# A change to a kernel

A Trainium2 kernel in raw Bass. Each change is traced through the code before it is run; then its result is given, and at the end why.

## The inputs

From the reference program:

~~~python
kernel_name = 'mk_gps_d1_gnn_r8_370fe0'
~~~

The reference program's inputs, by name, type and shape:

~~~text
x: float32 [6250, 256]
src: int32 [106250]
dst: int32 [106250]
L0_gnn_W1: float32 [256, 512]
L0_gnn_attn_l1: float32 [8, 64]
L0_gnn_attn_r1: float32 [8, 64]
L0_gnn_W2: float32 [512, 256]
L0_gnn_attn_l2: float32 [1, 256]
L0_gnn_attn_r2: float32 [1, 256]
L0_mix_Wq: float32 [256, 256]
L0_mix_Wkv: float32 [512, 256]
L0_mix_Wproj: float32 [256, 256]
L0_mix_bproj: float32 [256]
L0_ffn_Wr: float32 [256, 8]
L0_ffn_br: float32 [8]
L0_ffn_W1: float32 [8, 256, 256]
L0_ffn_b1: float32 [8, 256]
L0_ffn_g1: float32 [8, 256]
L0_ffn_be1: float32 [8, 256]
L0_ffn_m1: float32 [8, 256]
L0_ffn_v1: float32 [8, 256]
L0_ffn_W2: float32 [8, 256, 256]
L0_ffn_b2: float32 [8, 256]
L0_ffn_g2: float32 [8, 256]
L0_ffn_be2: float32 [8, 256]
L0_ffn_m2: float32 [8, 256]
L0_ffn_v2: float32 [8, 256]
L0_ffn_Wo: float32 [8, 256, 256]
L0_ffn_bo: float32 [8, 256]
~~~

## The kernel

This version passes the check below. Parts that the changes do not touch are left out, as marked.

~~~python
import concourse.bass as bass
from concourse import mybir
from contextlib import ExitStack
F32 = mybir.dt.float32
BF16 = mybir.dt.bfloat16
I32 = mybir.dt.int32
ALU = mybir.AluOpType
ACT = mybir.ActivationFunctionType
AX = mybir.AxisListType
P = 128
NODES = 6250
D = 256
NB = 49
NP = NB * P
EDGES = 106250
G = 17
# ... lines 17 to 25 left out
GB = 7
GN = GB * P // 2
assert P * T >= EDGES and NP >= NODES and NB % GB == 0
class Layer:
    def __init__(self, name, heads, width, act_heads):
        self.name, self.heads, self.width = name, heads, width
        self.dim = width // heads
        self.table = width + 8
        self.row = width + 2 * heads
        self.den = width
        self.max = width + heads
        self.act_heads = act_heads
L1 = Layer("l1", 8, 512, 5)
L2 = Layer("l2", 1, 256, 1)
def wait(eng, sem, value):
    if not isinstance(value, int) or value > 0:
        eng.wait_ge(sem, value)
def sweep(eng, body, first=None):
    body(0, 0, 0)
    body(1, 1, 0)
    with eng.Fori(1, NB // 2, 1) as t:
        body(t * 2, 0, t)
        body(t * 2 + 1, 1, t)
    body(NB - 1, 0, NB // 2)
# ... lines 50 to 55 stand in the diff
        self.passed = passed
    def __call__(self, ins):
        ins.then_inc(self.sem, 1)
        self.n += 1
        return ins
    def done(self):
        self.eng.wait_ge(self.sem, self.base + self.n)
    def block(self, n, per):
        self.base, self.n, self.per = n * per, 0, per
    def end(self):
        assert self.n == self.per, (self.n, self.per)
def broad(ap, n):
    return ap.unsqueeze(len(ap.shape)).to_broadcast([*ap.shape, n])
class Scope:
    def __init__(self, nc, tag):
        self.nc, self.tag, self.stack, self.held = nc, tag, ExitStack(), []
# ... lines 72 to 80 left out
    def sb(self, name, shape, dt=F32):
        return self.stack.enter_context(self.nc.sbuf_tensor(f"{self.tag}_{name}", shape, dt))
    def ps(self, name, shape, dt=F32):
        return self.stack.enter_context(self.nc.psum_tensor(f"{self.tag}_{name}", shape, dt))
    def sem(self, name):
        self.held.append(self.nc.alloc_semaphore(f"{self.tag}_{name}"))
        return self.held[-1]
    def sems(self, name, n=2):
        return [self.sem(f"{name}{i}") for i in range(n)]
    def block(self):
        return self.stack.enter_context(self.nc.Block())
def node_pass(nc, a, k):
    with Scope(nc, "na") as s:
# ... lines 94 to 103 left out
        lo_i = s.sb("lo_i", [P, T], I32)
        hi = s.sb("hi", [P, T])
# ... lines 106 to 112 stand in the diff
        sd = s.sb("sd", [P, NB])
        rstd = s.sb("rstd", [P, NB])
        xn = s.sb("xn", [P, 2, D])
        xt = s.sb("xt", [P, 2, 2, P])
        frow = s.sb("frow", [P, 2, L1.table])
# ... lines 118 to 122 left out
        qexp = s.sb("qexp", [P, 2, D])
# ... lines 124 to 126 left out
        p_q = s.ps("p_q", [P, 512])
# ... lines 128 to 130 left out
        loaded, edges_in = s.sem("loaded"), s.sem("edges_in")
        iota_made, step = s.sem("iota_made"), s.sem("step")
        const_ready, wlr_ready = s.sem("const_ready"), s.sem("wlr_ready")
        x_in = s.sems("x_in", GB)
        passed, mv_ready, rstd_ready = s.sem("passed"), s.sem("mv_ready"), s.sem("rstd_ready")
        xn_ready, t_ready, xt_ready = s.sem("xn_ready"), s.sem("t_ready"), s.sem("xt_ready")
        proj_ready, q_ready = s.sem("proj_ready"), s.sem("q_ready")
        row_copied, row_out = s.sem("row_copied"), s.sems("row_out")
        kmin_ready, kexp_ready, kv_ready = s.sem("kmin_ready"), s.sem("kexp_ready"), s.sem("kv_ready")
        qmin_ready, qexp_ready, q_kept = s.sem("qmin_ready"), s.sem("qexp_ready"), s.sem("q_kept")
# ... lines 141 to 143 left out
        block = s.block()
        @block.sync
        def _(sp):
            for i in range(GB):
                n = i * GB
                sp.dma_start(x[:, n:n + GB, :], a["x"][n * P:(n + GB) * P, :].rearrange("(n p) d -> p n d", p=P)
                             ).then_inc(x_in[i], 16)
            sp.dma_start(k.dst[:, :], a["dst"]).then_inc(edges_in, 16)
            sp.dma_start(k.src[:, :], a["src"]).then_inc(edges_in, 16)
            sp.dma_start(w1[:, :, :], a["w1"].rearrange("(k p) n -> p k n", p=P)).then_inc(loaded, 16)
            sp.dma_start(wkv[:, :, :], a["wkv"].rearrange("(k p) n -> p k n", p=P)).then_inc(loaded, 16)
            sp.dma_start(wq[:, :, :], a["wq"].rearrange("(k p) n -> p k n", p=P)).then_inc(loaded, 16)
            sp.dma_start(alr[:, 0, :], a["al1"].to_broadcast([P, 512])).then_inc(loaded, 16)
            sp.dma_start(alr[:, 1, :], a["ar1"].to_broadcast([P, 512])).then_inc(loaded, 16)
            sp.wait_ge(blanked, 1)
            starts = a["starts"].rearrange("(p c t) h -> p c (t h)", p=P, c=GB)
# ... lines 160 to 165 stand in the diff
            nc.gpsimd.iota(iop_i[:, :], [[0, 1]], base=0, channel_multiplier=1).then_inc(iota_made, 1)
            nc.gpsimd.memset(blank[:, :], 0.0).then_inc(blanked, 1)
        @block.vector
        def _(dve):
            c = Steps(dve, step, passed)
# ... lines 171 to 183 left out
            dve.wait_ge(loaded, 5 * 16)
# ... lines 185 to 206 left out
            def norm(n, b):
                wait(dve, t_ready, n - 1)
                nc.vector.tensor_scalar(xn[:, b, :], x[:, bass.ds(n, 1), :].rearrange("p a d -> p (a d)"),
                                        mv[:, bass.ds(n, 1), 0:1].rearrange("p a d -> p (a d)"),
                                        rstd[:, bass.ds(n, 1)], ALU.subtract, ALU.mult).then_inc(xn_ready, 1)
            norm(0, 0)
            def vec(n, b, use):
# ... lines 214 to 228 left out
                nc.vector.tensor_scalar(qmin[:, b, :], p_q[:, 0:D], 0.0, None, ALU.min).then_inc(qmin_ready, 1)
                nc.vector.tensor_copy(vext[:, b, :, 0:P], p_kv[b][:, D:2 * D].rearrange("p (m v) -> p m v", m=2))
                wait(dve, row_out[b], use * 16)
                nc.vector.tensor_copy(frow[:, b, 512:520], p_q[:, D:D + 8])
                nc.vector.tensor_copy(k.er[:, bass.ds(n, 1), :].rearrange("p a h -> p (a h)"),
                                      p_q[:, D + 8:D + 16]).then_inc(lr_copied, 1)
                dve.wait_ge(kexp_ready, n + 1)
# ... lines 236 to 244 stand in the diff
            c(nc.vector.memset(k.cbd[:, :, :], 0.0))
            c(nc.vector.memset(k.kbd[:, :, :], 0.0))
            c.done()
            for m in range(2):
                at = m * (P + 1)
                for h in range(P // MH):
                    r = slice(h * MH, (h + 1) * MH)
                    nc.vector.tensor_copy(k.cbd[r, m, r], p_c[r, at + h * MH:at + (h + 1) * MH])
                    c(nc.vector.tensor_copy(k.kbd[r, m, r], p_c[r, at + P:at + P + 1].to_broadcast([MH, MH])))
# ... lines 254 to 256 left out
        def _(act):
            act.wait_ge(mv_ready, 1)
            nc.scalar.activation(sd[:, :], rstd[:, :], ACT.Sqrt).then_inc(rstd_ready, 1)
            def sca(n, b, use):
                act.wait_ge(t_ready, n + 1)
                wait(act, proj_ready, n - 1)
                nc.scalar.copy(xt[:, b, :, :], p_t[b][:, 0:D].rearrange("p (m v) -> p m v", m=2)).then_inc(xt_ready, 1)
                act.wait_ge(kmin_ready, n + 1)
                nc.scalar.activation(kexp[:, b, :], kmin[:, b, :], ACT.Exp).then_inc(kexp_ready, 1)
                act.wait_ge(qmin_ready, n + 1)
                nc.scalar.activation(qexp[:, b, :], qmin[:, b, :], ACT.Exp).then_inc(qexp_ready, 1)
                wait(act, row_out[b], use * 16)
                nc.scalar.copy(frow[:, b, 0:512], p_f[b][:, :]).then_inc(row_copied, 1)
                act.wait_ge(row_copied, n + 1)
                act.wait_ge(lr_copied, n + 1)
                act.dma_start(a["table1"][bass.ds(n * P, P), :], frow[:, b, :]).then_inc(row_out[b], 16)
# ... lines 273 to 278 left out
        def _(pe):
# ... lines 280 to 285 left out
            def products(n, b):
# ... lines 287 to 318 left out
            pe.wait_ge(loaded, 5 * 16)
            nc.tensor.matmul(p_acc[:, 0:CW + P], zero[:, 0:P], zero[:, :], start=True, stop=False, skip_group_check=True)
            transposes(0, 0)
            def mat(n, b, use):
                if not (isinstance(n, int) and n == NB - 1):
                    transposes(n + 1, 1 - b)
                products(n, b)
                count(n, b)
                if not (isinstance(n, int) and n == 0):
                    context(n - 1, 1 - b)
            sweep(pe, mat)
# ... lines 330 to 332 left out
def scatter_starts(nc, a, k, pool, done):
    for n in range(NB):
        nc.gpsimd.indirect_dma_start(
# ... lines 336 to 345 stand in the diff
        ones = s.sb("ones", [P, P])
        below = s.sb("below", [NB, NB])
        cum = s.sb("cum", [NB, P])
        lead = s.sb("lead", [NB, 1])
        place = s.sb("place", [NB, 3, P])
# ... lines 351 to 385 stand in the diff
            scatter_starts(nc, a, k, pool, scattered)
        @block.vector
        def _(dve):
            c = Steps(dve, step)
            nc.vector.memset(nxt[:, :], -1).then_inc(nxt_set, 1)
# ... lines 391 to 393 left out
            c(nc.vector.tensor_tensor_scan(cum[:, :], ones[0:NB, :], k.hist[:, :], 0.0, ALU.mult, ALU.add))
# ... lines 395 to 400 left out
            nc.vector.tensor_scalar(own_row[:, :], k.ident[:, :], own[:, 0:1], None, ALU.mult).then_inc(sum_asked, 1)
            dve.wait_ge(nxt_in, 16)
# ... lines 403 to 430 left out
            c(nc.vector.tensor_tensor(cross[:, :], cross[:, :], k.has[:, :], ALU.mult))
            c(nc.vector.tensor_scalar(strip[:, 0, :], strip[:, 0, :], -float(P), None, ALU.add))
            c.done()
# ... lines 434 to 457 stand in the diff
            nc.tensor.matmul(p_s[:, 0:P], ones[:, :], own_row[:, :], start=True, stop=True)
            nc.tensor.matmul(p_s[0:NB, P:P + 1], below[:, :], cum[:, P - 1:P], start=True, stop=True).then_inc(summed, 1)
            pe.wait_ge(turn_asked, 1)
# ... lines 461 to 484 stand in the diff
    table, er_table, sums, tails = a["table" + i_], a["er" + i_], a["sums" + i_], a["tails" + i_]
    G1 = G + 1
    with Scope(nc, "e" + i_) as s:
# ... lines 488 to 490 left out
        rows = s.sb("rows", [P, 2, G, L.table])
# ... lines 492 to 509 left out
        sc = s.sb("sc", [P, 2, H])
# ... lines 511 to 514 left out
        p_t = s.ps("p_t", [P, 512])
        p_d = s.ps("p_d", [P, 512])
        er_in, er0_in, step, er_ready = s.sem("er_in"), s.sem("er0_in"), s.sem("step"), s.sem("er_ready")
        idx_ready, rows_in = s.sem("idx_ready"), s.sems("rows_in")
        passed, passed_sp, d_ready, wr_ready = s.sem("passed"), s.sem("passed_sp"), s.sem("d_ready"), s.sem("wr_ready")
        scaled, summed = s.sem("scaled"), s.sem("summed")
        dm_ready, den_ready = s.sems("dm_ready"), s.sem("den_ready")
        stored = s.sems("stored")
        max_asked, max_spread = s.sem("max_asked"), s.sem("max_spread")
# ... lines 524 to 540 stand in the diff
            sp.wait_ge(tail_out, 32)
            sp.wait_ge(stored[0], 16 * NB)
            sp.wait_ge(stored[1], 16 * NB)
        @block.gpsimd
        def _(pool):
            nc.gpsimd.indirect_dma_start(out=er0[:, :], out_offset=None, in_=er_table,
                                         in_offset=bass.IndirectOffsetOnAxis(ap=k.dst[:, 0:1], axis=0)).then_inc(er0_in, 16)
            def gather(n, b, use):
                wait(pool, summed, (n - 1) * G)
                nc.gpsimd.sem_inc(passed)
                nc.gpsimd.tensor_copy(idx[:, b, :], k.src[:, bass.ds(n * G, G)]).then_inc(idx_ready, 1)
                pool.wait_ge(idx_ready, n + 1)
                nc.gpsimd.sem_inc(passed)
                for g in range(G):
                    nc.gpsimd.indirect_dma_start(out=rows[:, b, g, :], out_offset=None, in_=table,
                                                 in_offset=bass.IndirectOffsetOnAxis(ap=idx[:, b, g:g + 1], axis=0)
                                                 ).then_inc(rows_in[b], 16)
            sweep(pool, gather)
        @block.vector
        def _(dve):
# ... lines 561 to 582 left out
            def batch(n, b, use):
# ... lines 584 to 604 left out
                nc.vector.tensor_tensor(d[:, :, 1:G1], eext[:, :, 1:G1], mext[:, b, :, 1:G1], ALU.subtract).then_inc(d_ready, 1)
# ... lines 606 to 609 left out
                wait(dve, stored[0], n * 16)
# ... lines 611 to 619 left out
                c(nc.vector.tensor_tensor(wr[:, b, :, 0:1], wr[:, b, :, 0:1], dext[:, 1 - b, :, G:G1], ALU.mult))
                dve.wait_ge(scaled, n * G + 1)
                nc.vector.tensor_tensor(ring[:, 0, 0, 0:W], ring[:, 0, 0, 0:W], rows[:, b, 0, 0:W], ALU.add).then_inc(summed, 1)
                c.done()
                nc.vector.tensor_tensor_scan(dext[:, b, :, :].rearrange(flat), kext[:, :, :].rearrange(flat),
                                             wr[:, b, :, :].rearrange(flat), 0.0, ALU.mult, ALU.add).then_inc(den_ready, 1)
                for i, (c0, c1) in enumerate(HALVES):
# ... lines 627 to 632 stand in the diff
                        nc.vector.scalar_tensor_tensor(ring[:, i, j - c0, 0:W], prev, kext[:, 0, j + 1:j + 2],
                                                       rows[:, b, j, 0:W], ALU.mult, ALU.add).then_inc(summed, 1)
                c.end()
            sweep(dve, batch)
            c.base, c.n = NB * per + start, 0
# ... lines 638 to 640 left out
            c(nc.vector.tensor_scalar(om[:, :], k.open[:, :], -1.0, BIG, ALU.add, ALU.mult))
# ... lines 642 to 654 left out
            nc.vector.tensor_tensor(sc[:, 0, :], mm[:, :], gm[:, :], ALU.subtract).then_inc(exp_asked, 1)
# ... lines 656 to 664 left out
            nc.vector.tensor_copy(tl[:, L.max:R], gm[:, :]).then_inc(tail_ready, 1)
        @block.scalar
        def _(act):
            def weights(n, b, use):
                act.wait_ge(d_ready, n + 1)
                wait(act, summed, (n - 1) * G)
                nc.scalar.activation(wr[:, b, :, :].rearrange("p h j -> p (h j)"),
                                     d[:, :, :].rearrange("p h j -> p (h j)"), ACT.Exp).then_inc(wr_ready, 1)
                act.wait_ge(wr_ready, n + 1)
                for i, (c0, c1) in enumerate(HALVES):
                    for j in range(c0, c1):
                        for h in range(AH):
                            at = slice(h * dim, (h + 1) * dim)
# ... lines 678 to 681 left out
                    wait(act, stored[i], n * 16)
                    nc.scalar.copy(ring[:, i, 0:c1 - c0, W:W + H], dext[:, b, :, 1 + c0:1 + c1].rearrange("p h j -> p j h"))
                    nc.scalar.copy(ring[:, i, 0:c1 - c0, L.max:R],
                                   mext[:, b, :, 1 + c0:1 + c1].rearrange("p h j -> p j h")).then_inc(dm_ready[i], 1)
            act.wait_ge(er_ready, 1)
            sweep(act, weights)
            act.wait_ge(exp_asked, 1)
# ... lines 689 to 694 stand in the diff
                last = nc.tensor.matmul(p_m[i][:, 0:w], ones[:, :], diag[:, 4 * i:min(4 * i + 4, H), :].rearrange("p h v -> p (h v)"),
# ... lines 696 to 700 left out
def join_maxima(nc, c, L, rows, m, d):
    c(nc.vector.tensor_tensor(m, rows[:, 0, L.max:L.row], rows[:, 1, L.max:L.row], ALU.max))
    c.done()
    return nc.vector.tensor_tensor(d, rows[:, :, L.max:L.row], m.unsqueeze(1).to_broadcast([P, 2, L.heads]), ALU.subtract)
JOIN_STEPS = 7
def join_sums(nc, c, L, rows, s, q, rec, has, out):
    H, W = L.heads, L.width
# ... lines 708 to 717 left out
    for i in range(2):
        v = rows[:, i, 0:W].rearrange("p (h e) -> p h e", h=H)
        c(nc.vector.tensor_tensor(v, v, broad(q[:, i, :], L.dim), ALU.mult))
    c.done()
    return nc.vector.tensor_tensor(out, rows[:, 0, 0:W], rows[:, 1, 0:W], ALU.add)
def hidden_pass(nc, a, k):
    L = L1
    with Scope(nc, "hi") as s:
        w2 = s.sb("w2", [P, 4, D])
# ... lines 727 to 738 stand in the diff
        ex = s.sb("ex", [P, 2, 512])
        hid = s.sb("hid", [P, 2, 512])
        ht = s.sb("ht", [P, 2, 4, P])
        frow = s.sb("frow", [P, 2, L2.table])
# ... lines 743 to 749 stand in the diff
        scattered, step1, step2 = s.sem("scattered"), s.sem("step1"), s.sem("step2")
        block = s.block()
        @block.sync
        def _(sp):
            sp.dma_start(w2[:, :, :], a["w2"].rearrange("(k p) n -> p k n", p=P)).then_inc(loaded, 16)
            sp.dma_start(alr[:, 0, :], a["al2"].to_broadcast([P, D])).then_inc(loaded, 16)
            sp.dma_start(alr[:, 1, :], a["ar2"].to_broadcast([P, D])).then_inc(loaded, 16)
        def scatter(pool, n):
            pool.wait_ge(er_kept, n + 1)
            nc.gpsimd.indirect_dma_start(
                out=a["starts"], out_offset=bass.IndirectOffsetOnAxis(ap=k.first[:, n:n + 1], axis=0),
                in_=k.er[:, n, :], in_offset=None, bounds_check=P * T - 1, oob_is_err=False).then_inc(scattered, 16)
# ... lines 762 to 776 stand in the diff
        def _(dve):
            c, c1, c2 = Steps(dve, step), Steps(dve, step1), Steps(dve, step2)
            c(nc.vector.memset(wlr[:, :, :], 0.0))
            c.done()
            dve.wait_ge(loaded, 48)
            for lr in range(2):
                c(nc.vector.tensor_tensor(prod[:, :, :], w2[:, :, :], alr[:, lr:lr + 1, :].to_broadcast([P, 4, D]), ALU.mult))
                c.done()
# ... lines 785 to 822 stand in the diff
                nc.scalar.copy(ht[:, b, :, :].rearrange("p k v -> p (k v)"), p_t[b][:, :]).then_inc(ht_ready, 1)
                act.wait_ge(f_ready, n + 1)
                wait(act, row_out[b], use * 16)
                nc.scalar.copy(frow[:, b, :], p_f[b][:, 0:L2.table]).then_inc(row_copied, 1)
                nc.scalar.copy(k.er[:, bass.ds(n, 1), :].rearrange("p a h -> p (a h)"),
# ... lines 828 to 845 stand in the diff
            act.wait_ge(er_out, 16)
            act.wait_ge(row_out[0], 16 * (NB // 2 + 1))
            act.wait_ge(row_out[1], 16 * (NB // 2))
        @block.tensor
        def _(pe):
            pe.wait_ge(loaded, 48)
            pe.wait_ge(wlr_ready, 1)
            def mat(n, b, use):
                pe.wait_ge(hid_ready, n + 1)
                wait(pe, ht_ready, n - 1)
                for kt in range(4):
                    last = nc.tensor.transpose(p_t[b][:, kt * P:(kt + 1) * P], hid[:, b, kt * P:(kt + 1) * P], k.ident[:, :])
                last.then_inc(t_ready, 1)
                pe.wait_ge(ht_ready, n + 1)
                wait(pe, er_kept, n - 1)
                for kt in range(4):
                    nc.tensor.matmul(p_f[b][:, 0:D], ht[:, b, kt, :], w2[:, kt, :], start=kt == 0, stop=kt == 3)
                for kt in range(4):
                    last = nc.tensor.matmul(p_f[b][:, D:D + 16], ht[:, b, kt, :], wlr[:, kt, :], start=kt == 0, stop=kt == 3)
                last.then_inc(f_ready, 1)
            sweep(pe, mat)
def final_pass(nc, a, k):
    L = L2
    GR = NB // GB
    FILLS = 9 * 4
    with Scope(nc, "fi") as s:
# ... lines 872 to 878 left out
        rows = s.sb("rows", [P, GB, 2, L.row])
        m = s.sb("m", [P, GB, 1])
        d = s.sb("d", [P, GB, 2, 1])
        sc = s.sb("sc", [P, GB, 2, 1])
        q = s.sb("q", [P, GB, 2, 1])
        rec = s.sb("rec", [P, GB, 1])
        agg = s.sb("agg", [P, GB, D])
        res = s.sb("res", [P, GB, D])
# ... lines 887 to 904 left out
        p_t = [s.ps(f"p_t{i}", [P, 512]) for i in range(2)]
        loaded, bn_in, step, bn_ready = s.sem("loaded"), s.sem("bn_in"), s.sem("step"), s.sem("bn_ready")
        sd_asked, sd_done, passed = s.sem("sd_asked"), s.sem("sd_done"), s.sem("passed")
        rows_in, res_in, joined = s.sems("rows_in", GB), s.sem("res_in"), s.sem("joined")
        d_ready, sc_ready, x_ready = s.sem("d_ready"), s.sem("sc_ready"), s.sem("x_ready")
        xn_ready, t_ready, xt_ready = s.sem("xn_ready"), s.sem("t_ready"), s.sem("xt_ready")
        gate_ready, lg_ready, lge_ready = s.sem("gate_ready"), s.sem("lg_ready"), s.sem("lge_ready")
        w_ready, wt_turned, wt_ready = s.sem("w_ready"), s.sem("wt_turned"), s.sem("wt_ready")
# ... lines 913 to 926 stand in the diff
                sp.dma_start(res[:, :, :], a["res"][bass.ds(g * (GB * P), GB * P), :].rearrange("(n p) d -> p n d", p=P)
                             ).then_inc(res_in, 16)
            def first():
                load(0, 0, 0)
                for i, name in enumerate(("b1", "g1", "be1", "m1", "v1", "b2", "g2", "be2", "m2", "v2")):
                    sp.dma_start(bn[:, i, :], a[name].rearrange("p e k -> p (e k)")).then_inc(bn_in, 16)
                for i, name in enumerate(("f1", "f2", "fo")):
                    sp.dma_start(wf[i][:, :, :, :], a[name].rearrange("e (k p) n -> p e k n", p=P)).then_inc(loaded, 16)
                sp.dma_start(wr[:, :, :], a["wr"].rearrange("(k p) n -> p k n", p=P)).then_inc(loaded, 16)
                sp.dma_start(br[:, :], a["br"].to_broadcast([P, E])).then_inc(loaded, 16)
                sp.dma_start(bo[:, :], a["bo"]).then_inc(loaded, 16)
            def main(g, b, use, more):
                if more:
                    wait_apart(sp, nc.sync, x_ready, g + 1, passed)
                    load(g + 1, 1 - b, use + b)
                wait_apart(sp, nc.sync, y_added, (g + 1) * FILLS, passed)
                sp.dma_start(a["out"][bass.ds(g * (GB * P), GB * P), :].rearrange("(n p) d -> p n d", p=P),
                             y[:, b, :, :]).then_inc(y_out[b], 16)
            groups(sp, first, main)
            sp.wait_ge(y_out[0], 16 * (GR // 2 + 1))
            sp.wait_ge(y_out[1], 16 * (GR // 2))
# ... lines 948 to 956 left out
        def _(dve):
# ... lines 958 to 978 left out
            def maxima(g):
                for i in range(GB):
                    dve.wait_ge(rows_in[i], g * 32 + 32)
                    join_maxima(nc, c, L, rows[:, i, :, :], m[:, i, :], d[:, i, :, :]).then_inc(d_ready, 1)
            def sums(g, b, use, blocks):
# ... lines 984 to 1044 left out
            def first():
                prepare(0)
                maxima(0)
                sums(0, 0, 0, range(GB))
                spread(0)
                norm(0, 0)
                gate_logits(0)
                gate_weights(0, 0)
                assert c.n == PER, c.n
            def main(g, b, use, more):
# ... lines 1055 to 1072 left out
        def _(act):
# ... lines 1074 to 1076 left out
            def exponents(g):
                for i in range(GB):
                    act.wait_ge(d_ready, g * GB + (i + 1))
                    wait(act, joined, g * GB + (i + 1 - GB))
                    nc.scalar.activation(sc[:, i, :, :], d[:, i, :, :], ACT.Exp).then_inc(sc_ready, 1)
# ... lines 1082 to 1106 left out
            def first():
                exponents(0)
                root(0)
                turned(0, 0)
                gates(0)
                weights(0, 0)
            def main(g, b, use, more):
# ... lines 1114 to 1130 left out
        def _(pe):
# ... lines 1132 to 1183 left out
            def first():
                transposes(0, 0)
                gate(0, 0)
                turn_weights(0, 0)
            def main(g, b, use, more):
                outputs(g, b, -1)
                layer(g, b, 0, 0)
                for e in range(E):
                    layer(g, b, e, 1)
                    if more and e == 6:
                        transposes(g + 1, 1 - b)
                    if more and e == 7:
                        gate(g + 1, 1 - b)
                    if e < E - 1:
                        layer(g, b, e + 1, 0)
                    outputs(g, b, e)
                if more:
                    turn_weights(g + 1, 1 - b)
            groups(pe, first, main)
def gps_kernel(nc, a):
    with Scope(nc, "k") as k:
# ... lines 1205 to 1213 left out
        k.first = k.sb("first", [P, NB], I32)
        k.last = k.sb("last", [P, NB], I32)
        k.tail = k.sb("tail", [P, NB], I32)
# ... lines 1217 to 1235 stand in the diff
def kernel(**inputs):
    import numpy as np
# ... lines 1238 to 1270 left out
~~~

## The check

Each version is built for the chip and then run in the instruction-level simulator with its race detector on. The run must end, and the outputs must be finite and agree with the reference within bounds. A version can fail by a data race, a semaphore race, a deadlock, NaN or inf, wrong values, a read of memory that it has not written, or a refusal by the build. The simulator fills memory that was never written with NaN and refuses most reads of bytes that still belong to an earlier tile.

## Change 1, to the kernel above

~~~diff
--- before.py
+++ after.py
@@ -50,6 +50,15 @@
 def wait_apart(eng, own, sem, value, passed):
     eng.wait_ge(sem, value)
     own.sem_inc(passed)
+def groups(eng, first, main):
+    last = NB // GB - 1
+    first()
+    main(0, 0, 0, True)
+    with eng.Fori(0, (last - 2) // 2, 1) as t:
+        main(t * 2 + 1, 1, t, True)
+        main(t * 2 + 2, 0, t + 1, True)
+    main(last - 1, 1, (last - 1) // 2, True)
+    main(last, 0, last // 2, False)
 class Steps:
     def __init__(self, eng, sem, passed=None):
         self.eng, self.sem, self.base, self.n = eng, sem, 0, 0
@@ -106,7 +115,9 @@
         lo = s.sb("lo", [P, T])
         oneh = s.sb("oneh", [P, 2, G, NB], BF16)
         onel = s.sb("onel", [P, 2, G, P], BF16)
-        x = k.x
+        x = s.sb("x", [P, NB, D])
+        qt = s.sb("qt", [P, 2, D])
+        q_out, passed_sp = s.sems("q_out"), s.sem("passed_sp")
         blank = s.sb("blank", [P, T // GB * 8])
         stats = s.sb("stats", [P, NB, 6])
         mv = s.sb("mv", [P, NB, 2])
@@ -160,6 +171,12 @@
             for i in range(GB):
                 sp.dma_start(starts[:, i, :], blank[:, :]).then_inc(blank_out, 16)
             sp.wait_ge(blank_out, 16 * GB)
+            def keep_queries(n, b, use):
+                wait_apart(sp, nc.sync, q_kept, n + 1, passed_sp)
+                sp.dma_start(a["qt"][bass.ds(n * P, P), :], qt[:, b, :]).then_inc(q_out[b], 16)
+            sweep(sp, keep_queries)
+            sp.wait_ge(q_out[0], 16 * (NB // 2 + 1))
+            sp.wait_ge(q_out[1], 16 * (NB // 2))
         @block.gpsimd
         def _(pool):
             nc.gpsimd.iota(io_i[:, :], [[1, P]], base=0, channel_multiplier=0).then_inc(iota_made, 1)
@@ -236,9 +253,9 @@
                 nc.vector.scalar_tensor_tensor(kphi[:, b, :], p_kv[b][:, 0:D], 0.0, kexp[:, b, :],
                                                ALU.max, ALU.add).then_inc(kv_ready, 1)
                 dve.wait_ge(qexp_ready, n + 1)
+                wait(dve, q_out[b], use * 16)
                 nc.vector.scalar_tensor_tensor(
-                    k.qt[:, :, bass.ds(n * P, P)], p_q[:, 0:D].rearrange("p (m v) -> p m v", m=2), 0.0,
-                    qexp[:, b, :].rearrange("p (m v) -> p m v", m=2), ALU.max, ALU.add).then_inc(q_kept, 1)
+                    qt[:, b, :], p_q[:, 0:D], 0.0, qexp[:, b, :], ALU.max, ALU.add).then_inc(q_kept, 1)
             sweep(dve, vec)
             dve.wait_ge(acc_ready, 1)
             c.base, c.n = start, 0
@@ -336,10 +353,8 @@
             out=a["starts"], out_offset=bass.IndirectOffsetOnAxis(ap=k.first[:, n:n + 1], axis=0),
             in_=k.er[:, n, :], in_offset=None, bounds_check=P * T - 1, oob_is_err=False).then_inc(done, 16)
     pool.wait_ge(done, 16 * NB)
-def attention_pass(nc, a, k):
+def index_pass(nc, a, k):
     with Scope(nc, "at") as s:
-        wproj = s.sb("wproj", [P, 2, D])
-        bproj = s.sb("bproj", [P, D])
         nxt = s.sb("nxt", [P, 1], I32)
         own = s.sb("own", [P, 1])
         own_row = s.sb("own_row", [P, P])
@@ -351,35 +366,18 @@
         pl = s.sb("pl", [P, 3, NB])
         strip = s.sb("strip", [P, 2, NB])
         cross = s.sb("cross", [P, NB])
-        xb = s.sb("xb", [P, 2, D])
-        dmax = s.sb("dmax", [P, 2, D])
-        drec = s.sb("drec", [P, 2, D])
-        att = s.sb("att", [P, 2, 2, P])
-        res = s.sb("res", [P, 2, D])
-        p_ad = [s.ps(f"p_ad{i}", [P, 512]) for i in range(2)]
-        p_o = [s.ps(f"p_o{i}", [P, 512]) for i in range(2)]
         p_s = s.ps("p_s", [P, 512])
         p_r = s.ps("p_r", [P, 512])
-        loaded, step, nxt_in, nxt_set = s.sem("loaded"), s.sem("step"), s.sem("nxt_in"), s.sem("nxt_set")
+        step, nxt_in, nxt_set = s.sem("step"), s.sem("nxt_in"), s.sem("nxt_set")
         sum_asked, summed = s.sem("sum_asked"), s.sem("summed")
         turn_asked, turned = s.sem("turn_asked"), s.sem("turned")
         index_ready, scattered = s.sem("index_ready"), s.sem("scattered")
-        ad_ready, att_ready, o_ready = s.sem("ad_ready"), s.sem("att_ready"), s.sem("o_ready")
-        xb_ready, res_ready, res_out, passed = s.sem("xb_ready"), s.sem("res_ready"), s.sems("res_out"), s.sem("passed")
         block = s.block()
         @block.sync
         def _(sp):
             sp.wait_ge(nxt_set, 1)
             sp.dma_start(nxt[0:P - 1, :], a["dst"][1:P, 0:1],
                          allow_slow_non_contiguous=True).then_inc(nxt_in, 16)
-            sp.dma_start(wproj[:, :, :], a["wproj"].rearrange("(k p) n -> p k n", p=P)).then_inc(loaded, 16)
-            sp.dma_start(bproj[:, :], a["bproj"].to_broadcast([P, D])).then_inc(loaded, 16)
-            def store(n, b, use):
-                wait_apart(sp, nc.sync, res_ready, n + 1, passed)
-                sp.dma_start(a["res"][bass.ds(n * P, P), :], res[:, b, :]).then_inc(res_out[b], 16)
-            sweep(sp, store)
-            sp.wait_ge(res_out[0], 16 * (NB // 2 + 1))
-            sp.wait_ge(res_out[1], 16 * (NB // 2))
         @block.gpsimd
         def _(pool):
             pool.wait_ge(index_ready, 1)
@@ -434,24 +432,6 @@
             c(nc.vector.tensor_tensor(strip[:, 0, :], strip[:, 0, :], cross[:, :], ALU.mult))
             c.done()
             nc.vector.tensor_scalar(k.tail[:, :], strip[:, 0, :], float(P), None, ALU.add).then_inc(index_ready, 1)
-            start = c.n
-            dve.wait_ge(loaded, 32)
-            def vec(n, b, use):
-                c.base, c.n = n * 3 + start, 0
-                dve.wait_ge(ad_ready, n + 1)
-                c(nc.vector.tensor_scalar(dmax[:, b, :], p_ad[b][:, D:2 * D], 1e-6, None, ALU.max))
-                c(nc.vector.tensor_tensor(xb[:, b, :], k.x[:, bass.ds(n, 1), :].rearrange("p a d -> p (a d)"),
-                                          bproj[:, :], ALU.add))
-                c.done()
-                c(nc.vector.reciprocal(drec[:, b, :], dmax[:, b, :]))
-                c.done()
-                wait(dve, o_ready, n - 1)
-                nc.vector.tensor_tensor(att[:, b, :, :].rearrange("p m v -> p (m v)"), p_ad[b][:, 0:D], drec[:, b, :],
-                                        ALU.mult).then_inc(att_ready, 1)
-                dve.wait_ge(o_ready, n + 1)
-                wait(dve, res_out[b], use * 16)
-                nc.vector.tensor_tensor(res[:, b, :], p_o[b][:, 0:D], xb[:, b, :], ALU.add).then_inc(res_ready, 1)
-            sweep(dve, vec)
         @block.tensor
         def _(pe):
             pe.wait_ge(sum_asked, 1)
@@ -461,24 +441,76 @@
             for i in range(3):
                 last = nc.tensor.transpose(p_r[:, i * NB:(i + 1) * NB], place[:, i, :], k.ident[0:NB, 0:NB])
             last.then_inc(turned, 1)
-            pe.wait_ge(loaded, 32)
-            def sums(n, b):
-                wait(pe, att_ready, n - 1)
-                for m in range(2):
-                    q = k.qt[:, m:m + 1, bass.ds(n * P, P)].rearrange("p a v -> p (a v)")
-                    nc.tensor.matmul(p_ad[b][:, m * P:(m + 1) * P], k.cbd[:, m, :], q, start=True, stop=True)
-                    last = nc.tensor.matmul(p_ad[b][:, D + m * P:D + (m + 1) * P], k.kbd[:, m, :], q, start=True, stop=True)
-                last.then_inc(ad_ready, 1)
-            sums(0, 0)
-            def mat(n, b, use):
-                if not (isinstance(n, int) and n == NB - 1):
-                    sums(n + 1, 1 - b)
-                pe.wait_ge(att_ready, n + 1)
-                wait(pe, res_ready, n - 1)
-                for m in range(2):
-                    last = nc.tensor.matmul(p_o[b][:, 0:D], att[:, b, m, :], wproj[:, m, :], start=m == 0, stop=m == 1)
-                last.then_inc(o_ready, 1)
-            sweep(pe, mat)
+class Attention:
+    def __init__(self, nc, a, k, s):
+        self.nc, self.a, self.k = nc, a, k
+        self.wproj = s.sb("wproj", [P, 2, D])
+        self.bproj = s.sb("bproj", [P, D])
+        self.q = s.sb("q", [P, 2, D])
+        self.x = s.sb("x", [P, 2, D])
+        self.xb = s.sb("xb", [P, 2, D])
+        self.dmax = s.sb("dmax", [P, 2, D])
+        self.att = s.sb("att", [P, 2, 2, P])
+        self.res = s.sb("res", [P, 2, D])
+        self.p_ad = [s.ps(f"p_ad{i}", [P, 512]) for i in range(2)]
+        self.p_o = [s.ps(f"p_o{i}", [P, 512]) for i in range(2)]
+        self.loaded, self.step, self.passed = s.sem("mix_loaded"), s.sem("mix_step"), s.sem("mix_passed")
+        self.q_in, self.x_in, self.res_out = s.sems("q_in"), s.sems("x_in"), s.sems("res_out")
+        self.ad_ready, self.att_ready, self.o_ready = s.sem("ad_ready"), s.sem("att_ready"), s.sem("o_ready")
+        self.res_ready, self.x_added = s.sem("res_ready"), s.sem("x_added")
+    def load_weights(self, sp):
+        a = self.a
+        sp.dma_start(self.wproj[:, :, :], a["wproj"].rearrange("(k p) n -> p k n", p=P)).then_inc(self.loaded, 16)
+        sp.dma_start(self.bproj[:, :], a["bproj"].to_broadcast([P, D])).then_inc(self.loaded, 16)
+    def load(self, sp, n, b):
+        at = bass.ds(n * P, P)
+        if not isinstance(n, int) or n >= 2:
+            wait_apart(sp, self.nc.sync, self.ad_ready, n - 1, self.passed)
+            wait_apart(sp, self.nc.sync, self.res_ready, n - 1, self.passed)
+        sp.dma_start(self.q[:, b, :], self.a["qt"][at, :]).then_inc(self.q_in[b], 16)
+        sp.dma_start(self.x[:, b, :], self.a["x"][at, :]).then_inc(self.x_in[b], 16)
+    def store(self, sp, n, b):
+        wait_apart(sp, self.nc.sync, self.res_ready, n + 1, self.passed)
+        sp.dma_start(self.a["res"][bass.ds(n * P, P), :], self.res[:, b, :]).then_inc(self.res_out[b], 16)
+    def stored(self, sp):
+        sp.wait_ge(self.res_out[0], 16 * (NB // 2 + 1))
+        sp.wait_ge(self.res_out[1], 16 * (NB // 2))
+    def quotient(self, dve, n, b, use):
+        nc, c = self.nc, Steps(dve, self.step)
+        c.base = n * 2
+        dve.wait_ge(self.ad_ready, n + 1)
+        c(nc.vector.tensor_scalar(self.dmax[:, b, :], self.p_ad[b][:, D:2 * D], 1e-6, None, ALU.max))
+        c.done()
+        c(nc.vector.reciprocal(self.dmax[:, b, :], self.dmax[:, b, :]))
+        c.done()
+        nc.vector.tensor_tensor(self.att[:, b, :, :].rearrange("p m v -> p (m v)"), self.p_ad[b][:, 0:D],
+                                self.dmax[:, b, :], ALU.mult).then_inc(self.att_ready, 1)
+    def residual(self, dve, n, b, use):
+        nc = self.nc
+        if isinstance(n, int) and n == 0:
+            dve.wait_ge(self.loaded, 32)
+        dve.wait_ge(self.o_ready, n + 1)
+        dve.wait_ge(self.x_in[b], use * 16 + 16)
+        wait(dve, self.res_out[b], use * 16)
+        nc.vector.tensor_tensor(self.xb[:, b, :], self.p_o[b][:, 0:D], self.x[:, b, :], ALU.add).then_inc(self.x_added, 1)
+        dve.wait_ge(self.x_added, n + 1)
+        nc.vector.tensor_tensor(self.res[:, b, :], self.xb[:, b, :], self.bproj[:, :], ALU.add).then_inc(self.res_ready, 1)
+    def products(self, pe, n, b, use):
+        nc, k = self.nc, self.k
+        if isinstance(n, int) and n == 0:
+            pe.wait_ge(self.loaded, 32)
+        pe.wait_ge(self.q_in[b], use * 16 + 16)
+        wait(pe, self.att_ready, n - 1)
+        for m in range(2):
+            q = self.q[:, b, m * P:(m + 1) * P]
+            nc.tensor.matmul(self.p_ad[b][:, m * P:(m + 1) * P], k.cbd[:, m, :], q, start=True, stop=True)
+            last = nc.tensor.matmul(self.p_ad[b][:, D + m * P:D + (m + 1) * P], k.kbd[:, m, :], q, start=True, stop=True)
+        last.then_inc(self.ad_ready, 1)
+        pe.wait_ge(self.att_ready, n + 1)
+        wait(pe, self.res_ready, n - 1)
+        for m in range(2):
+            last = nc.tensor.matmul(self.p_o[b][:, 0:D], self.att[:, b, m, :], self.wproj[:, m, :], start=m == 0, stop=m == 1)
+        last.then_inc(self.o_ready, 1)
 def edge_pass(nc, a, k, L):
     H, W, R, dim, AH = L.heads, L.width, L.row, L.dim, L.act_heads
     i_ = L.name[1]
@@ -524,17 +556,27 @@
         exp_asked, exp_done = s.sem("exp_asked"), s.sem("exp_done")
         tail_asked, tail_summed = s.sem("tail_asked"), s.sem("tail_summed")
         tail_ready, tail_out = s.sem("tail_ready"), s.sem("tail_out")
+        mix = Attention(nc, a, k, s) if L is L2 else None
         block = s.block()
         @block.sync
         def _(sp):
             sp.dma_start(er[:, :, :], a["starts"].rearrange("(p t) h -> p t h", p=P)).then_inc(er_in, 16)
             out = sums.rearrange("(p t) r -> p t r", p=P)
+            if mix:
+                mix.load_weights(sp)
+                mix.load(sp, 0, 0)
             def store(n, b, use):
+                if mix and not (isinstance(n, int) and n == NB - 1):
+                    mix.load(sp, n + 1, 1 - b)
                 for i, (c0, c1) in enumerate(HALVES):
                     wait_apart(sp, nc.sync, summed, n * G + c1, passed_sp)
                     wait_apart(sp, nc.sync, dm_ready[i], n + 1, passed_sp)
                     sp.dma_start(out[:, bass.ds(n * G + c0, c1 - c0), :], ring[:, i, 0:c1 - c0, :]).then_inc(stored[i], 16)
+                if mix:
+                    mix.store(sp, n, b)
             sweep(sp, store)
+            if mix:
+                mix.stored(sp)
             sp.wait_ge(tail_ready, 1)
             sp.dma_start(tails[0:P, :], tl[:, :]).then_inc(tail_out, 16)
             sp.dma_start(tails[P:P + 1, :], none[:, :]).then_inc(tail_out, 16)
@@ -627,6 +669,10 @@
                     if i == 1:
                         wait(dve, stored[1], n * 16)
                     for j in range(max(c0, 1), c1):
+                        if mix and j == 3:
+                            mix.quotient(dve, n, b, use)
+                        if mix and j == 12:
+                            mix.residual(dve, n, b, use)
                         prev = ring[:, i, j - c0 - 1, 0:W] if j > c0 else ring[:, 1 - i, LENGTH[1 - i] - 1, 0:W]
                         dve.wait_ge(scaled, n * G + (j + 1))
                         dve.wait_ge(summed, n * G + j)
@@ -689,6 +735,8 @@
             nc.scalar.activation(sc[:, 1, :], sc[:, 0, :], ACT.Exp).then_inc(exp_done, 1)
         @block.tensor
         def _(pe):
+            if mix:
+                sweep(pe, lambda n, b, use: mix.products(pe, n, b, use))
             pe.wait_ge(max_asked, 1)
             for i in range((H + 3) // 4):
                 w = min(4, H) * P
@@ -727,12 +775,12 @@
         alr = s.sb("alr", [P, 2, D])
         prod = s.sb("prod", [P, 4, D])
         wlr = s.sb("wlr", [P, 4, 16])
-        rows = s.sb("rows", [P, 2, 2, L.row])
-        m = s.sb("m", [P, 2, 8])
-        d = s.sb("d", [P, 2, 2, 8])
-        sc = s.sb("sc", [P, 2, 2, 8])
-        q = s.sb("q", [P, 2, 2, 8])
-        rec = s.sb("rec", [P, 2, 8])
+        rows = s.sb("rows", [P, 2 * GB, 2, L.row])
+        m = s.sb("m", [P, GB, 8])
+        d = s.sb("d", [P, GB, 2, 8])
+        sc = s.sb("sc", [P, 2, GB, 2, 8])
+        q = s.sb("q", [P, 2, GB, 2, 8])
+        rec = s.sb("rec", [P, GB, 8])
         agg = s.sb("agg", [P, 2, 512])
         pos = s.sb("pos", [P, 2, 512])
         neg = s.sb("neg", [P, 2, 512])
@@ -743,7 +791,7 @@
         p_t = [s.ps(f"p_t{i}", [P, 512]) for i in range(2)]
         p_f = [s.ps(f"p_f{i}", [P, 512]) for i in range(2)]
         loaded, step, wlr_ready = s.sem("loaded"), s.sem("step"), s.sem("wlr_ready")
-        rows_in, d_ready, sc_ready = s.sems("rows_in"), s.sem("d_ready"), s.sem("sc_ready")
+        rows_in, d_ready, sc_ready = s.sems("rows_in", 2 * GB), s.sem("d_ready"), s.sem("sc_ready")
         agg_ready, neg_ready, pos_ready, ex_ready = s.sem("agg_ready"), s.sem("neg_ready"), s.sem("pos_ready"), s.sem("ex_ready")
         hid_ready, t_ready, ht_ready, f_ready = s.sem("hid_ready"), s.sem("t_ready"), s.sem("ht_ready"), s.sem("f_ready")
         er_kept, row_copied, row_out, er_out = s.sem("er_kept"), s.sem("row_copied"), s.sems("row_out"), s.sem("er_out")
@@ -762,15 +810,15 @@
         @block.gpsimd
         def _(pool):
             for n in range(NB):
-                b = n % 2
-                wait(pool, agg_ready, n - 1)
+                b = n % (2 * GB)
+                wait(pool, agg_ready, n - 2 * GB + 1)
                 for i, (at, src) in enumerate([(k.last, a["sums1"]), (k.tail, a["tails1"])]):
                     nc.gpsimd.indirect_dma_start(out=rows[:, b, i, :], out_offset=None, in_=src,
                                                  in_offset=bass.IndirectOffsetOnAxis(ap=at[:, n:n + 1], axis=0)
                                                  ).then_inc(rows_in[b], 16)
-                if n >= 4:
-                    scatter(pool, n - 4)
-            for n in range(NB - 4, NB):
+                if n >= 2 * GB:
+                    scatter(pool, n - 2 * GB)
+            for n in range(NB - 2 * GB, NB):
                 scatter(pool, n)
             pool.wait_ge(scattered, 16 * NB)
         @block.vector
@@ -785,38 +833,62 @@
                 last = c(nc.vector.tensor_reduce(wlr[:, :, 8 * lr:8 * lr + 1], prod[:, :, :], AX.X, ALU.add))
                 c.done()
             nc.vector.memset(prod[:, 0, 0:1], 0.0).then_inc(wlr_ready, 1)
-            def maxima(n, b, use):
-                c1.base, c1.n = n, 0
-                dve.wait_ge(rows_in[b], use * 32 + 32)
-                wait(dve, sc_ready, n - 1)
-                join_maxima(nc, c1, L, rows[:, b, :, :], m[:, b, :], d[:, b, :, :]).then_inc(d_ready, 1)
+            def shares(g, gb):
+                c1.block(g, 6)
+                at = rows[:, gb * GB:(gb + 1) * GB, :, :]
+                for i in range(GB):
+                    if not isinstance(g, int):
+                        dve.wait_ge(rows_in[gb * GB + i], (g - gb) * 16 + 32)
+                    else:
+                        dve.wait_ge(rows_in[gb * GB + i], g // 2 * 32 + 32)
+                c1(nc.vector.tensor_tensor(m[:, :, :], at[:, :, 0, L.max:L.row], at[:, :, 1, L.max:L.row], ALU.max))
+                c1.done()
+                wait(dve, sc_ready, g)
+                nc.vector.tensor_tensor(d[:, :, :, :], at[:, :, :, L.max:L.row],
+                                        m[:, :, :].unsqueeze(2).to_broadcast([P, GB, 2, 8]), ALU.subtract).then_inc(d_ready, 1)
+                dve.wait_ge(sc_ready, g + 1)
+                c1(nc.vector.tensor_tensor(q[:, gb, :, :, :], at[:, :, :, L.den:L.max], sc[:, gb, :, :, :], ALU.mult))
+                c1.done()
+                c1(nc.vector.tensor_tensor(rec[:, :, :], q[:, gb, :, 0, :], q[:, gb, :, 1, :], ALU.add))
+                c1.done()
+                c1(nc.vector.reciprocal(rec[:, :, :], rec[:, :, :]))
+                c1.done()
+                c1(nc.vector.tensor_tensor(rec[:, :, :], rec[:, :, :], broad(k.has[:, bass.ds(g * GB, GB)], 8), ALU.mult))
+                c1.done()
+                c1(nc.vector.tensor_tensor(q[:, gb, :, :, :], sc[:, gb, :, :, :],
+                                           rec[:, :, :].unsqueeze(2).to_broadcast([P, GB, 2, 8]), ALU.mult))
+                c1.done()
+                c1.end()
             def elu(n, b):
                 dve.wait_ge(ex_ready, n + 1)
                 wait(dve, t_ready, n - 1)
                 nc.vector.scalar_tensor_tensor(hid[:, b, :], ex[:, b, :], -1.0, pos[:, b, :], ALU.add,
                                                ALU.add).then_inc(hid_ready, 1)
-            def vec(n, b, use):
-                if not (isinstance(n, int) and n == NB - 1):
-                    maxima(n + 1, 1 - b, use + b)
-                c2.block(n, JOIN_STEPS)
-                dve.wait_ge(sc_ready, n + 1)
-                wait(dve, ex_ready, n - 1)
-                join_sums(nc, c2, L, rows[:, b, :, :], sc[:, b, :, :], q[:, b, :, :], rec[:, b, :],
-                          k.has[:, bass.ds(n, 1)], agg[:, b, :]).then_inc(agg_ready, 1)
-                c2.end()
-                dve.wait_ge(agg_ready, n + 1)
-                nc.vector.tensor_scalar(neg[:, b, :], agg[:, b, :], 0.0, None, ALU.min).then_inc(neg_ready, 1)
-                if not (isinstance(n, int) and n == 0):
-                    elu(n - 1, 1 - b)
-            maxima(0, 0, 0)
-            sweep(dve, vec)
+            def main(g, gb, gu, more):
+                for i in range(GB):
+                    n, b = g * GB + i, (gb + i) % 2
+                    at = rows[:, gb * GB + i, :, :]
+                    for j in range(2):
+                        v = at[:, j, 0:512].rearrange("p (h e) -> p h e", h=8)
+                        last = nc.vector.tensor_tensor(v, v, broad(q[:, gb, i, j, :], L.dim), ALU.mult)
+                    last.then_inc(step2, 1)
+                    dve.wait_ge(step2, n + 1)
+                    wait(dve, ex_ready, n - 1)
+                    nc.vector.tensor_tensor(agg[:, b, :], at[:, 0, 0:512], at[:, 1, 0:512], ALU.add).then_inc(agg_ready, 1)
+                    if not (isinstance(n, int) and n == 0):
+                        elu(n - 1, 1 - b)
+                    dve.wait_ge(agg_ready, n + 1)
+                    nc.vector.tensor_scalar(neg[:, b, :], agg[:, b, :], 0.0, None, ALU.min).then_inc(neg_ready, 1)
+                    if more and i == 5:
+                        shares(g + 1, 1 - gb)
+            groups(dve, lambda: shares(0, 0), main)
             elu(NB - 1, 0)
         @block.scalar
         def _(act):
-            def exponents(n, b):
-                act.wait_ge(d_ready, n + 1)
-                wait(act, agg_ready, n - 1)
-                nc.scalar.activation(sc[:, b, :, :], d[:, b, :, :], ACT.Exp).then_inc(sc_ready, 1)
+            def exponents(g, gb):
+                act.wait_ge(d_ready, g + 1)
+                wait(act, agg_ready, (g - 1) * GB)
+                nc.scalar.activation(sc[:, gb, :, :, :], d[:, :, :, :], ACT.Exp).then_inc(sc_ready, 1)
             def out(n, b, use):
                 act.wait_ge(t_ready, n + 1)
                 wait(act, f_ready, n - 1)
@@ -828,18 +900,19 @@
                                p_f[b][:, D + 8:D + 16]).then_inc(er_kept, 1)
                 act.wait_ge(row_copied, n + 1)
                 act.dma_start(a["table2"][bass.ds(n * P, P), :], frow[:, b, :]).then_inc(row_out[b], 16)
-            def sca(n, b, use):
-                if not (isinstance(n, int) and n == NB - 1):
-                    exponents(n + 1, 1 - b)
-                act.wait_ge(agg_ready, n + 1)
-                wait(act, hid_ready, n - 1)
-                nc.scalar.activation(pos[:, b, :], agg[:, b, :], ACT.Relu)
-                act.wait_ge(neg_ready, n + 1)
-                nc.scalar.activation(ex[:, b, :], neg[:, b, :], ACT.Exp).then_inc(ex_ready, 1)
-                if not (isinstance(n, int) and n == 0):
-                    out(n - 1, 1 - b, use - 1 + b)
-            exponents(0, 0)
-            sweep(act, sca)
+            def main(g, gb, gu, more):
+                for i in range(GB):
+                    n, b = g * GB + i, (gb + i) % 2
+                    act.wait_ge(agg_ready, n + 1)
+                    wait(act, hid_ready, n - 1)
+                    nc.scalar.activation(pos[:, b, :], agg[:, b, :], ACT.Relu)
+                    act.wait_ge(neg_ready, n + 1)
+                    nc.scalar.activation(ex[:, b, :], neg[:, b, :], ACT.Exp).then_inc(ex_ready, 1)
+                    if more and i == 5:
+                        exponents(g + 1, 1 - gb)
+                    if not (isinstance(n, int) and n == 0):
+                        out(n - 1, 1 - b, gu * GB + (gb * GB + i - 1) // 2)
+            groups(act, lambda: exponents(0, 0), main)
             out(NB - 1, 0, NB // 2)
             act.wait_ge(er_kept, NB)
             act.dma_start(a["er2"].rearrange("(n p) h -> p n h", p=P), k.er[:, :, :]).then_inc(er_out, 16)
@@ -913,14 +986,6 @@
         h_filled, h_kept = s.sem("h_filled"), s.sem("h_kept")
         y_filled, y_added, y_out = s.sem("y_filled"), s.sem("y_added"), s.sems("y_out")
         block = s.block()
-        def groups(eng, first, main):
-            first()
-            main(0, 0, 0, True)
-            with eng.Fori(0, (GR - 3) // 2, 1) as t:
-                main(t * 2 + 1, 1, t, True)
-                main(t * 2 + 2, 0, t + 1, True)
-            main(GR - 2, 1, (GR - 2) // 2, True)
-            main(GR - 1, 0, (GR - 1) // 2, False)
         @block.sync
         def _(sp):
             def load(g, b, use):
@@ -1217,19 +1282,16 @@
         k.has = k.sb("has", [P, NB])
         k.group = k.sb("group", [P, P])
         k.open = k.sb("open", [P, 1])
-        with Scope(nc, "kq") as q:
-            k.x = q.sb("x", [P, NB, D])
-            k.qt = q.sb("qt", [P, 2, NP])
-            k.cbd = q.sb("cbd", [P, 2, P])
-            k.kbd = q.sb("kbd", [P, 2, P])
-            node_pass(nc, a, k)
-            attention_pass(nc, a, k)
+        k.cbd = k.sb("cbd", [P, 2, P])
+        k.kbd = k.sb("kbd", [P, 2, P])
+        node_pass(nc, a, k)
+        index_pass(nc, a, k)
         edge_pass(nc, a, k, L1)
         hidden_pass(nc, a, k)
         edge_pass(nc, a, k, L2)
         final_pass(nc, a, k)
 _SHAPES = {
-    "table1": (NP, L1.table), "table2": (NP, L2.table), "er1": (NP, 8), "er2": (NP, 8), "res": (NP, D),
+    "table1": (NP, L1.table), "table2": (NP, L2.table), "er1": (NP, 8), "er2": (NP, 8), "qt": (NP, D), "res": (NP, D),
     "starts": (P * T, 8), "sums1": (P * T, L1.row), "sums2": (P * T, L2.row),
     "tails1": (P + 1, L1.row), "tails2": (P + 1, L2.row),
 }
~~~

### Trace

1. The hunks in order.
 - `groups` moves to module level, with `last = NB // GB - 1`.
 - node_pass: `x` becomes local; `qt` [P,2,D], `q_out` and `passed_sp` are new; SP gains `keep_queries`; DVE writes `qt[:, b, :]`.
 - attention_pass becomes `index_pass`, losing the attention buffers, banks and semaphores.
 - class `Attention`: eight SBUF buffers, four banks, 14 semaphores.
 - edge_pass: `mix` for L2 only, with calls on SP, DVE and PE.
 - hidden_pass: `rows` has 14 slots; `m`, `d`, `sc`, `q`, `rec` are per group; `rows_in` becomes 14 semaphores; pool, DVE and ACT loops are redone.
 - final_pass loses its local `groups`.
 - `k.cbd` and `k.kbd` move to `k`; DRAM `qt` is added.

2. `groups`. NB//GB = 7, so `last` = 6. The calls are main(0), then Fori over 2 trips giving 1,2 and 3,4, then main(5,1,2) and main(6,0,3,False). The old form had (7-3)//2 = 2 trips with the same bodies. final_pass is unchanged by it.

3. node_pass queries. Can DVE overwrite `qt[b]` while it is being stored? Block n waits `wait(dve, q_out[b], use * 16)`: n=2 waits 16 (store 0), n=47 has use 23 and waits 368 (23 stores on slot 1), n=48 waits 384. SP stores after `q_kept` n+1. The final waits are 25*16 and 24*16, matching 25 even and 24 odd blocks. SP reaches this sweep after `blank_out`, which depends only on the pool memset and the DMAs. Reads of `p_q` still precede `q_kept`. Closed.

4. Layout of the query round trip. Formerly `k.qt[:, m, n*P+v]` held p_q column m*128+v. Now `qt[:, b, :]` holds the same 256 columns, goes to DRAM rows n*P+p, and returns to `self.q[:, b, :]`; the matmul takes `self.q[:, b, m * P:(m + 1) * P]`. The bytes are the same. `self.x` takes `a["x"][n*P+p]`, which is what `"(n p) d -> p n d"` put in the old x.

5. `index_pass`. The removed loads took `loaded` and the waits on it with them, on DVE and PE alike. What remains waits on nxt_set, nxt_in, sum_asked, summed, turn_asked, turned, index_ready, scattered and step, all with printed or untouched producers. Nothing printed uses the removed names.

6. Attention loads. `load(n+1)` in store n waits ad_ready >= n and res_ready >= n, meaning block n-1 is done; that is the former user of the slot for n+1. For n+1 = 1 the test `n >= 2` skips both waits, correctly. PE waits `q_in[b]` at use*16+16: block 2 waits 32, two loads on slot 0. The third load on that slot needs ad_ready 3, so no mixed increments meet the wait.

7. PE side. p_ad[b] is rewritten after att_ready >= n-1, so the multiply of n-2 has read it. p_o[b] is rewritten after res_ready >= n-1. Each pair b has its own bank, so a DVE read never shares a bank with a PE write in progress. Each of the four p_ad matmuls is a complete group covering its own columns, so clearing bits in the bank does not disturb data.

8. The quotient no longer has the old `wait(dve, o_ready, n - 1)`. Does `att[b]` get overwritten while PE reads it? residual(n-2) on DVE waited `o_ready` >= n-1, two batches earlier on the same queue. Closed. `dmax[b]` is rewritten after ad_ready n+1, which PE raised only after att_ready n-1. The in-place reciprocal waits on mix_step; base n*2 matches two increments per block.

9. Residual. `xb` is waited through `x_added` n+1 before it is read. `res[b]` waits `res_out[b]` use*16; the store of n-2 implies the last reader of xb[b] ended too. bproj is covered by `loaded` 32 at n = 0. Each VectorE instruction has one PSUM input only (p_ad or p_o), within the Trainium skill's PSUM rule.

10. Can the edge pass of L2 hang? Batch 0 at j=3 waits ad_ready 1; PE needs mix_loaded 32 and q_in[0] 16, both issued by SP before its sweep. At batch n, the load for n was issued at the start of SP iteration n-1, which needs res_ready n-1 from batch n-2. SP's `mix.store(n)` waits for residual n at j=12 of batch n. That batch also waits stored[1] n, issued in SP iteration n-1 before `mix.store(n-1)`. No cycle. PE's sweep ends before `max_asked`; the printed start of the tensor block shows no per-batch PE work it could delay. Banks: p_t, p_d, p_ad and p_o make 6, plus p_m, whose allocation is left out; its loop runs once for H=1.

11. hidden_pass pool. Slot n % 14 is reused after agg_ready >= n-13: n=14 waits 1, n=48 waits 35. Slot gb*7+i is that same slot. `rows_in` counts: g=0 and g=1 wait 32; g=2 waits (2-0)*16+32 = 64; g=5 waits (5-1)*16+32 = 96 (blocks 7, 21, 35); g=6, an int, waits 6//2*32+32 = 128 (four uses). All exact.

12. Pool progress. shares(g+1) needs gathers up to n = 7g+13, each after agg_ready 7g at most and after scatter up to block 7g-2. er_kept for 7g-2 comes from ACT's out() in iteration 7g-1, whose hid was made by DVE in iteration 7g-1. DVE calls shares at i=5 of group g, later than both. No cycle.

13. `shares` on DVE. Six c1 calls are counted: max, q, sum, reciprocal, has, q; `c1.block(g, 6)` agrees. m to d is waited. d is rewritten after sc_ready >= g. ACT exponents(g) raises g+1 and DVE waits that before using sc. rec and q steps each have done(). q[1-gb] was last read by main(g-1), whose `step2` was waited. sc[gb] is rewritten after agg_ready (g-1)*7, after shares(g-2) finished.
 Broadcast m has three free dims [7,2,8] in a 3-D pattern; legal by the layout names in the Trainium skill's page on DVE scalar operands, if the partition is separate as the SBUF page's step/num description has it.

14. `main` on DVE. Only the second multiply increments step2. Is the first covered? ScalarE/VectorE queues are strict FIFO per the PSUM page of the Trainium skill, and the increment sits on the later engine instruction, so its completion follows the first's. step2 reaches n+1 once per block.
 agg[b] waits ex_ready n-1, covering relu and Exp of n-2, and neg[b] is free by that same wait. elu(n-1) needs Exp of n-1, whose neg was issued one iteration earlier.

15. ACT. At i=5 exponents(g+1) follows Exp of i=5, whose neg precedes DVE's shares; out(i=4) comes afterwards, so DVE's wait on sc_ready is met. For out's use: n-1 = 14gu+7gb+i-1, halved gives gu*7+(7gb+i-1)//2; n=14 gives 7-1 = 6 = 13//2. The last, out(48,0,24), agrees. Parity (gb+i)%2 equals n%2.

16. Space. hidden rows are 14*2*528*4 = 59136 bytes beside roughly 40 KiB of others. L2 mix adds 15 KiB to a pass whose rows and ring are half L1's. cbd and kbd add 2 KiB to the other passes; the whole total cannot be formed from the printed lines.

17. Weighing. No fault stands. The riskiest new access is DVE's rewrite of `att[b]` without its old wait, closed by `dve.wait_ge(self.o_ready, n + 1)` in the residual of n-2. Next is rows reuse, closed by `wait(pool, agg_ready, n - 2 * GB + 1)`. What remains is an unseen space or detector rule. A pass is forecast.

Verdict before the run: it passes the check (chance of passing: 82 in 100).

### Result

The version passed the check.

## Why change 1 passed

A near version deadlocked:

~~~text
DeadlockException: Deadlock detected!
simulate(): machine quiescent with 48 timeline(s) still parked — deadlock:
  core 0 I-2633: parked on SemWait { wait: SyncWait { sync_type: semaphore, id: 127, ant_name: Some("hi_er_kept"), wait_mode: sem_ge_imm, wait_value: Some(1), wait_reg: None }, receive_overhead_ns: 8 }
  core 0 I-3147: parked on SemWait { wait: SyncWait { sync_type: semaphore, id: 108, ant_name: Some("hi_rows_in5"), wait_mode: sem_ge_imm, wait_value: Some(32), wait_reg: None }, receive_overhead_ns: 11 }
[cut]
~~~

From that version to this one:

~~~diff
--- before.py
+++ after.py
@@ -817,7 +817,7 @@
                                                  in_offset=bass.IndirectOffsetOnAxis(ap=at[:, n:n + 1], axis=0)
                                                  ).then_inc(rows_in[b], 16)
-                if n >= 4:
-                    scatter(pool, n - 4)
-            for n in range(NB - 4, NB):
+                if n >= 2 * GB:
+                    scatter(pool, n - 2 * GB)
+            for n in range(NB - 2 * GB, NB):
                 scatter(pool, n)
             pool.wait_ge(scattered, 16 * NB)
~~~

The change could most easily have broken where Pool queues gathers and scatters in one in-order stream while DVE now consumes seven blocks at once. `shares(0, 0)` waits for `rows_in` of slots 0 to 6 at 32 each before any block proceeds. `scatter(pool, 0)` waits `er_kept` 1, which needs block 0 finished.

In the near version the guard was `if n >= 4: scatter(pool, n - 4)`. After gather 4 Pool parks on `er_kept` 1, so gather 5 is never issued. `shares` waits for slot 5 for ever. The message prints both ends: I-2633 on `hi_er_kept` at 1 and I-3147 on `hi_rows_in5` at 32. In the passing kernel the lag of 4 was safe because `maxima` waited for one block at a time.

Here `if n >= 2 * GB` puts the first scatter after gather 14. In general, Pool queues gather 7g+13 behind scatters only up to block 7g-2. ACT's `out` for that block runs in iteration 7g-1, before DVE reaches `shares(g+1)` at i = 5 of group g. Gather 7g+13 also waits only for `agg_ready` 7g.

The rule comes from the code: a blocking wait in a queue must not stand before work that its own satisfaction needs.

On a chip. No chip run of this version is shown, and a pass in the simulator leaves that open.

The trace in hindsight. The forecast was right. Step 12 decided it: the bounds 7g+13, 7g and 7g-2 recount correctly, and the lag of 14 is exactly what the near version lacked. The step did not write out `shares(0)`, the wait that hung there; its formula at g = -1 covers it with gathers up to 6. Step 17 placed the main risk at `att[b]` and at slot reuse, not at this lag. Step 13's pattern legality and step 14's reading of strict FIFO as completion order were inferences; the pass shows only that builder and simulator accept them. Step 10 left `p_m` and step 16 the space total open, resting on left-out lines; the pass settles both for the check.

To carry over. When a consumer is changed from one block to a whole group, check that the producer's queue holds, before the group's last load, no wait on a block whose finishing needs that load; here the scatter lag had to grow with the group.
